# A change to a kernel

A Trainium2 kernel in raw Bass. Each change is traced through the code before it is run; then its result is given, and at the end why.

## The inputs

From the reference program:

~~~python
kernel_name = 'mk_decoder_postln_d1_seqx_r4_51a430'
~~~

The reference program's inputs, by name, type and shape:

~~~text
x: float32 [4, 1024, 256]
ctx_1024: float32 [4, 154, 256]
L0_attn_W_in: float32 [1024, 256]
L0_attn_conv_w: float32 [512, 1, 4]
L0_attn_conv_b: float32 [512]
L0_attn_W_x: float32 [33, 512]
L0_attn_A_log: float32 [512, 16]
L0_attn_D_param: float32 [512]
L0_attn_W_dt: float32 [512, 1]
L0_attn_b_dt: float32 [512]
L0_attn_W_out: float32 [256, 512]
L0_xattn_Wq: float32 [256, 16, 16]
L0_xattn_Wk: float32 [256, 16, 16]
L0_xattn_Wv: float32 [256, 16, 16]
L0_xattn_bq: float32 [16, 16]
L0_xattn_bk: float32 [16, 16]
L0_xattn_bv: float32 [16, 16]
L0_xattn_Wo: float32 [16, 16, 256]
L0_xattn_bo: float32 [256]
L0_ffn_gate_W: float32 [256, 4]
L0_ffn_gate_b: float32 [4]
L0_ffn_W1: float32 [4, 256, 256]
L0_ffn_b1: float32 [4, 256]
L0_ffn_g1: float32 [4, 256]
L0_ffn_be1: float32 [4, 256]
L0_ffn_W2: float32 [4, 256, 256]
L0_ffn_b2: float32 [4, 256]
L0_ffn_g2: float32 [4, 256]
L0_ffn_be2: float32 [4, 256]
~~~

## The kernel

This version passes the check below. Parts that the changes do not touch are left out, as marked.

~~~python
import concourse.bass as bass
from concourse import mybir
from contextlib import ExitStack
import math
import numpy as np
F32 = mybir.dt.float32
BF16 = mybir.dt.bfloat16
ALU = mybir.AluOpType
ACT = mybir.ActivationFunctionType
AX = mybir.AxisListType
P = 128
BATCH, L, DM = 4, 1024, 256
DI, NS, TAPS = 512, 16, 4
CT = DI // P
KT = DM // P
# ... lines 16 to 21 left out
CTT = TC // P
# ... lines 23 to 25 left out
LN_EPS = 1e-5
# ... lines 27 to 29 left out
NL = L // HALF
# ... lines 31 to 33 left out
G = NH // HG
# ... lines 35 to 37 left out
TG = 4
def mamba_block(nc, x, xT, w_in, w_x, w_out, par, ident_sb, ident, sel_bc, sel_p, c_dram, x1, ahead, s_ahead, ps, early, late, shared,
                w, ctxT):
    with ExitStack() as ctx:
        def sb(name, shape, dt=F32):
            return ctx.enter_context(nc.sbuf_tensor(name, shape, dt))
        def sem(name):
            return ctx.enter_context(nc.semaphore(name))
# ... lines 46 to 48 left out
        w_ssm, diag_w, xi, w_gate, xT_sb, w_x_sb = (early[n] for n in ("w_ssm", "diag_w", "xi", "w_gate", "xT", "w_x"))
        dt_sb, u_sb, c_bc = (early[n] for n in ("dt", "u", "c_bc"))
# ... lines 51 to 54 left out
        w_out_sb = sb("w_out_sb", [P, CT, DM])
# ... lines 56 to 72 left out
        parts = sb("parts", [PARTS * BC, 2, TC], BF16)
        yg = sb("yg", [P, CTT, DI])
        y_sb = sb("y_sb", [P, CTT, DI])
        zc = y_sb
        res = sb("res", [P, 2, CTT, DM])
        total = sb("total", [P, CTT])
        spread = sb("spread", [P, CTT])
        squares = relu[:, 0, :]
        mean = sb("mean", [P, CTT])
        var = sb("var", [P, CTT])
        lnv = sb("lnv", [P, CTT])
# ... lines 84 to 90 stand in the diff
        w_ps = ps[:, 7, :]
        def col(name, j, k=0):
            first, per = PAR[name]
            return par_sb[:, first + j * per + k:first + j * per + k + 1]
        s_in_w = sem("s_in_w")
        s_ident = sem("s_ident")
        s_xi = sem("s_xi")
        s_xic = sem("s_xic")
        s_halo = sem("s_halo")
        s_v = sem("s_v")
        s_gate_w = sem("s_gate_w")
        s_par_in = sem("s_par_in")
        s_wc = sem("s_wc")
        s_const = sem("s_const")
        s_xT = [sem(f"s_xT{q}") for q in range(2)]
        s_res = [sem(f"s_res{q}") for q in range(2)]
        s_cb = [[sem(f"s_cb{q}{h}") for h in range(2)] for q in range(2)]
# ... lines 108 to 114 stand in the diff
        s_silu = sem("s_silu")
        s_gate = sem("s_gate")
        s_proj = sem("s_proj")
        s_projc = sem("s_projc")
        s_split = sem("s_split")
        s_lead = sem("s_lead")
        s_step = sem("s_step")
        s_abs = sem("s_abs")
        s_sp = sem("s_sp")
        s_dt = sem("s_dt")
        s_u = sem("s_u")
# ... lines 126 to 142 left out
        s_mv = sem("s_mv")
        s_nw = sem("s_nw")
# ... lines 145 to 156 left out
        def at(i, per, more=0):
            b, r = i
            return r * per + more if b is None else b * (CPB * per) + (r * per + more)
        def shift(i, n):
            return (i[0], i[1] + n)
# ... lines 162 to 169 left out
        def turns(eng, turn):
            for r in range(NCH):
                turn((None, r), prepare=r + 1 < NCH, finish=r >= 1, settle=r >= 2)
        block = ctx.enter_context(nc.Block())
        @block.sync
        def _(sp):
# ... lines 176 to 193 left out
            def turn(i, prepare, finish, settle):
                k = shift(i, 1)
                if i[0] is not None or i[1] + 2 < NCH:
                    sp.wait_ge(s_in, at(i, 4, 4))
                    load_xT(shift(i, 2))
                if prepare:
                    load_c(k)
                if settle:
                    store_x1(shift(i, -2))
                    sp.wait_ge(s_x1[i[1] % 2], loads(shift(i, -2)))
# ... lines 204 to 234 left out
        def _(pe):
# ... lines 236 to 286 left out
            def y_back(k, t):
                if t == 0:
                    more = k[0] is not None or k[1] + 2 < NCH
                    pe.wait_ge(s_y, at(k, 16, 48))
                    pe.wait_ge(s_abs, at(k, 2 * CT, 6 * CT) if more else 2 * CT * NCH)
                    if not more:
                        pe.wait_ge(s_r, at(k, CTT, 2 * CTT))
                        pe.wait_ge(s_qc, G + 1 + 2 * (k[1] - NCH + 2))
                    if k[1] == NCH - 3:
                        pe.wait_ge(s_kp, 2)
                else:
                    pe.wait_ge(s_yc, at(k, CTT, t))
                for j in range(CT):
                    last = nc.tensor.transpose(w_ps[:, j * P:(j + 1) * P], yg[:, t, j * P:(j + 1) * P], ident_sb[:, :])
                last.then_inc(s_yb, 1)
            def out_tile(k, t):
                if t == 0:
                    pe.wait_ge(s_yc, at(k, CTT, CTT))
                else:
                    pe.wait_ge(s_r, at(k, CTT, 2 * CTT + t))
                for j in range(CT):
                    nc.tensor.matmul(w_ps[:, 0:DM], y_sb[:, t, j * P:(j + 1) * P], w_out_sb[:, j, :],
                                     start=j == 0, stop=False)
                if t == 0:
                    pe.wait_ge(s_res[k[1] % 2], loads(k))
                nc.tensor.matmul(w_ps[:, 0:DM], ident_sb[:, :], res[:, k[1] % 2, t, :], start=False, stop=True)\
                  .then_inc(s_out, 1)
# ... lines 314 to 336 left out
            def context(u):
                half, c = u // KT, u % KT
# ... lines 339 to 343 left out
                for t in range(TT // 2):
                    last = nc.tensor.matmul(w_ps[:, t * P:(t + 1) * P], stage[:, half * (TT // 2) + t, c * P:(c + 1) * P],
# ... lines 346 to 360 left out
            def query(v):
                half, g = v // G, v % G
# ... lines 363 to 368 left out
                for c in range(KT):
                    last = nc.tensor.matmul(ps[:, 7 if v < G + 3 else 4, :], w["wq"][:, c, g * P:(g + 1) * P],
                                            x1T[:, c, half * HALF:(half + 1) * HALF], start=c == 0, stop=c == KT - 1)
# ... lines 372 to 412 left out
            def round_neg(half):
                pe.wait_ge(s_max, TOP * (half + 1))
                for g in range(G):
                    for t in range(TG):
                        last = nc.tensor.transpose(ps[:, 4 + g, t * P:(t + 1) * P], neg[half][:, t * G + g, :], ident_sb[:, :])
                last.then_inc(s_mt, 1)
            def turn(i, prepare, finish, settle):
                k, last = shift(i, 1), shift(i, -1)
                work = []
                if i[1] == NCH - 2:
                    work += [(10, lambda: keys(0))]
                if i[1] == NCH - 1:
                    work += [(0, lambda: keys(1)), (1, lambda: context(0)), (2, lambda: context(1)), (2, lambda: context(2)),
                             (3, lambda: context(3)), (3, lambda: values(False)), (4, lambda: values(True))]
                    work += [(5 + v, lambda v=v: query(v)) for v in range(G + 1)]
                    work += [(14, lambda: query(G + 1)), (15, lambda: query(G + 2))]
                if prepare:
                    work += [(0, lambda: in_proj(k, 0)), (1, lambda: in_proj(k, 1)), (2, lambda: conv(k, 0)),
# ... lines 431 to 439 stand in the diff
                    elif prepare:
                        b_row(k, n + 2 - NS)
                    if n >= LAG:
                        add_state(i, n - LAG)
                    elif finish:
                        add_state(last, NS + n - LAG)
                    for place, what in work:
                        if place == n:
                            what()
            pe.sem_inc(s_r, 2 * CTT)
            first = (None, 0)
# ... lines 451 to 498 left out
            y_back(last, 0)
            round_max(3)
            y_back(last, 1)
            round_max(4)
            out_tile(last, 0)
            round_max(5)
            out_tile(last, 1)
# ... lines 506 to 512 left out
        def _(act):
# ... lines 514 to 530 left out
            def take_z(k, t):
                act.wait_ge(s_in, at(k, 4, 2 + t + 1))
                nc.scalar.activation(zc[:, t, :], w_ps[:, :], ACT.Copy).then_inc(s_zc, 1)
            def silus(k):
                q = k[1] % 2
                nc.scalar.preload_act_table_set("silu_and_others")
                act.wait_ge(s_xc, at(k, CT, CT))
                nc.scalar.activation(xs[:, q, :, :], xs[:, q, :, :], ACT.Silu).then_inc(s_silu, 1)
                act.wait_ge(s_zc, at(k, CTT, CTT))
                if k[1] == 1:
                    nc.scalar.activation(gate[:, 0, :, :], gate[:, 0, :, :], ACT.Silu).then_inc(s_gate, 1)
                act.wait_ge(s_y, at(k, 16, 16))
                nc.scalar.activation(gate[:, q, :, :], zc[:, :, :], ACT.Silu).then_inc(s_gate, 1)
                nc.scalar.preload_act_table_set("natural_log_exp_and_others")
            def copies(k):
                act.wait_ge(s_proj, at(k, 1, 1))
                nc.scalar.activation(proj[:, k[1] % 2, :], w_ps[0:PROJ, 0:TC], ACT.Copy).then_inc(s_projc, 1)
                nc.scalar.activation(lead[:, :], w_ps[0:PARTS * BC, 0:TC], ACT.Identity,
                                     scale=par_sb[0:PARTS * BC, MASKS:MASKS + 1]).then_inc(s_projc, 1)
# ... lines 550 to 563 left out
            def softplus(k):
                d = dt_sb[:, k[1] % 2, :, :]
                act.wait_ge(s_abs, at(k, 2 * CT, 2 * CT))
                nc.scalar.activation(d, d, ACT.Exp, scale=-1.0).then_inc(s_sp, 1)
                act.wait_ge(s_sp, at(k, 2, 1))
                nc.scalar.activation(d, d, ACT.Ln, bias=1.0).then_inc(s_sp, 1)
            def take_y_back(k, t):
                act.wait_ge(s_yb, at(k, CTT, t + 1))
                nc.scalar.activation(y_sb[:, t, :], w_ps[:, :], ACT.Copy).then_inc(s_yc, 1)
            def take_sum(k, t):
                act.wait_ge(s_out, at(k, CTT, t + 1))
# ... lines 575 to 594 stand in the diff
            def step(i, n):
                for j in range(CT):
                    if j == 0:
                        if n == 0:
                            act.wait_ge(s_dt, at(i, 1, 1))
                        act.wait_ge(s_scan, at(i, 2 * NS, 2 * n + 2))
                        if n >= RING or not is_first(i):
                            nc.scalar.activation(carry[:, (n - RING) % NS, :], state[:, n % RING, :, TC - 1],
                                                 ACT.Copy).then_inc(s_carry, 1)
                    nc.scalar.activation(decay[:, n % RING, j, 1:], dt_sb[:, i[1] % 2, j, 1:], ACT.Exp,
                                         scale=negA[:, j * NS + n:j * NS + n + 1]).then_inc(s_decay, 1)
            def take_context(u):
                half, c = u // KT, u % KT
                act.wait_ge(s_xt, u + 1)
                nc.scalar.activation(x1T[:, c, half * HALF:(half + 1) * HALF], w_ps[:, :], ACT.Copy).then_inc(s_xtc, 1)
            def take_keys(h):
                if h == 0:
                    act.wait_ge(s_ahead, len(ahead) * 16)
                    nc.scalar.mul(w["bqk"][:, 0:G], w["bqk"][:, 0:G], HD ** -0.5).then_inc(s_bq, 1)
                act.wait_ge(s_kv if h else s_key, 1)
                for e in range(2):
                    g = 2 * h + e
                    nc.scalar.activation(kT[:, g, :], w_ps[:, e * TC:e * TC + S], ACT.Identity,
                                         bias=w["bqk"][:, G + g:G + g + 1]).then_inc(s_kp, 1)
            def spare_keys():
                act.wait_ge(s_kp, G)
                act.wait_ge(s_clear, 1)
                for j in range(HG):
                    rows = slice(BLK * j, BLK * (j + 1))
                    nc.scalar.activation(kTr[rows, :, BLK * j:BLK * j + SR], kT[rows, :, SM:S], ACT.Copy).then_inc(s_kvc, 1)
# ... lines 625 to 632 left out
                    nc.scalar.activation(v_rem[rows, :, BLK * j:BLK * (j + 1)],
                                         w_ps[rows, 0:P].rearrange("p (g c) -> p g c", c=BLK), ACT.Copy).then_inc(s_kvc, 1)
            def take_query(v):
                half, g = v // G, v % G
                act.wait_ge(s_q, v + 1)
                if v == 0:
                    act.wait_ge(s_bq, 1)
                    act.wait_ge(s_sc, RING + (NCH - 1) * NS)
                nc.scalar.activation(qT[:, g, half * HALF:(half + 1) * HALF], ps[:, 7 if v < G + 3 else 4, :], ACT.Identity,
                                     scale=HD ** -0.5, bias=w["bqk"][:, g:g + 1]).then_inc(s_qc, 1)
            def turn(i, prepare, finish, settle):
# ... lines 644 to 659 stand in the diff
                    work.append((13, lambda: take_keys(0)))
                if i[1] == NCH - 1:
                    work += [(4, lambda: take_keys(1)), (5, lambda: take_context(0)), (6, lambda: take_context(1)),
                             (6, lambda: take_context(2)), (7, lambda: take_context(3)), (7, lambda: take_values(False)),
                             (8, lambda: take_values(True))]
                    work += [(9 + v, lambda v=v: take_query(v)) for v in range(G + 1)]
                    work += [(15, lambda: spare_keys())]
                for n in range(NS):
                    step(i, n)
                    for place, what in work:
                        if place == n:
                            what()
            act.sem_inc(s_scan, RING * 2)
            act.wait_ge(s_zero, 1)
            act.sem_inc(s_y, 32)
            act.wait_ge(s_par_in, 16)
            nc.scalar.activation(negA[:, :], par_sb[:, 0:CT * NS], ACT.Exp).then_inc(s_par, 1)
            first, last = (None, 0), (None, NCH - 1)
            nc.scalar.preload_act_table_set("silu_and_others")
            for pair in range(2):
                act.wait_ge(s_xi, pair + 1)
# ... lines 681 to 687 left out
            nc.scalar.preload_act_table_set("natural_log_exp_and_others")
            copies(first)
            act.wait_ge(s_step, 1)
            for j in range(CT):
                nc.scalar.activation(dt_sb[:, 0, j, :], bu_ps[2][:, 0:TC], ACT.Abs,
                                     scale=col("W_dt", j), bias=col("b_dt", j)).then_inc(s_abs, 1)
            act.sem_inc(s_abs, CT)
            softplus(first)
            for t, src in ((0, w_ps[:, :]), (1, y_ps[:, DI:2 * DI])):
                act.wait_ge(s_in, CTT + t + 1)
                nc.scalar.activation(gate[:, 0, t, :], src, ACT.Copy).then_inc(s_zc, 1)
# ... lines 699 to 706 stand in the diff
            take_query(G + 3)
            guess(shift(last, -1))
            take_y_back(last, 0)
            normalise(shift(last, -1))
            take_y_back(last, 1)
            for t in range(CTT):
                take_sum(last, t)
            spreads(last)
            guess(last)
            normalise(last)
        @block.gpsimd
        def _(pool):
            def make_dt(k):
                q = k[1] % 2
                pool.wait_ge(s_sp, at(k, 2, 2))
                nc.gpsimd.tensor_tensor(dt_sb[:, q, :, :], dt_sb[:, q, :, :], relu[:, :, :], ALU.add).then_inc(s_dt, 1)
# ... lines 723 to 740 left out
                nc.gpsimd.tensor_tensor(inject[:, first:last, :], first_dA[:, k[1] % 2, first:last, :],
                                        carry[:, first:last, :], ALU.mult).then_inc(s_inj, 1)
            def split(k, step):
                q = k[1] % 2
                if step == 0:
                    pool.wait_ge(s_projc, at(k, 2, 2))
                    nc.gpsimd.tensor_tensor(rest[:, :], proj[0:PARTS * BC, q, :], lead[:, :], ALU.subtract)\
                      .then_inc(s_split, 1)
                else:
                    pool.wait_ge(s_lead, at(k, 1, 1))
                    nc.gpsimd.tensor_tensor(parts[:, q, :], rest[:, :], lead[:, :], ALU.subtract).then_inc(s_split, 1)
# ... lines 752 to 776 stand in the diff
            def turn(i, prepare, finish, settle):
# ... lines 778 to 788 stand in the diff
                for n in range(NS):
                    if n % (NS // 2) == 0:
                        pool.wait_ge(s_cb[q][n // (NS // 2)], loads(i))
                    pool.wait_ge(s_scan, at(i, 2 * NS, (RING + n + 1) * 2))
                    pool.wait_ge(s_sum, at(i, NS, n + 1))
                    nc.gpsimd.tensor_tensor(state_c[:, n % RING, :, :], state[:, n % RING, :, :],
                                            c_bc[:, q, n, :].unsqueeze(1).to_broadcast([P, CT, TC]),
                                            ALU.mult).then_inc(s_sc, 1)
                    for place, what in work:
# ... lines 798 to 817 stand in the diff
        def _(dve):
            def take_y(k):
                q = k[1] % 2
                dve.wait_ge(s_sum, at(k, NS, RING + NS))
                dve.wait_ge(s_gate, at(k, 1, 1))
                if not is_first(k):
                    dve.wait_ge(s_yb, at(k, CTT, 0))
                nc.vector.tensor_tensor(yg[:, :, :], y_ps[:, :].rearrange("p (t n) -> p t n", t=CTT), gate[:, q, :, :],
                                        ALU.mult).then_inc(s_y, 16)
            def make_bu(i, n, h):
                m = 2 * n + h
# ... lines 829 to 837 left out
            def add_carry(i, n, h):
# ... lines 839 to 847 left out
                nc.vector.tensor_tensor(begin, begin, inject[:, n, 2 * h:2 * h + 2], ALU.add).then_inc(s_bu, 1)
            def scans(i, n, h):
# ... lines 850 to 855 left out
                nc.vector.tensor_tensor_scan(state[:, n % RING, pair, :].rearrange("p j n -> p (j n)"),
                                             decay[:, n % RING, pair, :].rearrange("p j n -> p (j n)"),
                                             bu_ps[m % 3][:, :], 0.0, ALU.mult, ALU.add).then_inc(s_scan, 1)
            def step(i, n, prepare, between):
# ... lines 860 to 866 left out
                elif prepare:
                    make_bu(shift(i, 1), 0, 0)
# ... lines 869 to 872 left out
                elif prepare:
                    add_carry(shift(i, 1), 0, 0)
                between(4 * n + 3)
            def turn(i, prepare, finish, settle):
                last, old = shift(i, -1), shift(i, -2)
                work = []
                if finish:
                    work += [(4 * 2 + 1, lambda: take_y(last))]
                def between(place):
                    for p, what in work:
                        if p == place:
                            what()
                for n in range(NS):
                    step(i, n, prepare, between)
# ... lines 887 to 894 left out
            def round_neg(half):
                q = qT[:, :, half * HALF:(half + 1) * HALF]
                dve.wait_ge(s_mt, half + 1)
                nc.vector.tensor_tensor(q, q, ps[:, 4:4 + G, :], ALU.subtract).then_inc(s_qm, 1)
# ... lines 899 to 912 left out
            nc.vector.tensor_tensor(rest[:, :], proj[0:PARTS * BC, 0, :], lead[:, :], ALU.subtract).then_inc(s_split, 1)
# ... lines 914 to 917 left out
            for j in range(CT):
                nc.vector.tensor_scalar(relu[:, j, :], y_ps[:, 0:TC], col("W_dt", j), col("b_dt", j),
                                        ALU.mult, ALU.add).then_inc(s_v, 1)
            dve.wait_ge(s_lead, 1)
            nc.vector.tensor_tensor(parts[:, 0, :], rest[:, :], lead[:, :], ALU.subtract).then_inc(s_split, 1)
# ... lines 923 to 925 left out
            nc.vector.scalar_tensor_tensor(out=d, in0=relu[:, :, :], scalar=0.0, in1=d, op0=ALU.max,
                                           op1=ALU.add).then_inc(s_dt, 1)
# ... lines 928 to 940 left out
def attn_ffn_block(nc, x1, ctxT, ident_sb, w, ps, late, shared, bo, g2, be2, bias_rows, before, out):
    U = G * NL
    NT = TT // TG
    with ExitStack() as ctx:
        def sb(name, shape, dt=F32):
            return ctx.enter_context(nc.sbuf_tensor(name, shape, dt))
        def sem(name):
            return ctx.enter_context(nc.semaphore(name))
# ... lines 949 to 951 left out
        g2_sb = sb("g2_sb", [P, E * DM])
        be2_sb = sb("be2_sb", [P, E * DM])
        before_sb = sb("before_sb", [P, E * E])
        biases = sb("biases", [P, 2, E * DM])
        xa = sb("xa", [P, TT, DM])
# ... lines 957 to 959 left out
        big = sb("big", [P, 2, TG, E * DM])
# ... lines 961 to 965 left out
        bo_sb = sb("bo_sb", [P, DM])
        inv = sb("inv", [P, HALF // BLK])
        stats = sb("stats2", [P, TG * E, 6])
        mean = sb("mean2", [P, TG * E])
        var = sb("var2", [P, TG * E])
        lnv = sb("lnv2", [P, TG * E])
        rstd = sb("rstd2", [P, TG * E])
        newt = sb("newt2", [P, TG * E])
# ... lines 974 to 981 left out
        acc = sb("acc", [P, TT, DM])
# ... lines 983 to 1001 left out
        s_mv = sem("a_mv")
        s_nw = sem("a_nw")
# ... lines 1004 to 1029 left out
        STB = TG * E
# ... lines 1031 to 1073 left out
        def _(pe):
            def transposes(src, bank, done):
                for u in range(NL * KT):
                    half, k = u // KT, u % KT
                    for i in range(TG):
                        last = nc.tensor.matmul(ps[:, bank + u, i * P:(i + 1) * P],
                                                src[:, half * TG + i, k * P:(k + 1) * P], ident_sb[:, :],
# ... lines 1081 to 1105 left out
            def query(b, half, g):
                v = half * G + g
# ... lines 1108 to 1111 left out
                for k in range(KT):
                    last = nc.tensor.matmul(ps[:, 4 + g, :], wq_sb[:, k, g * P:(g + 1) * P],
                                            x1T[:, k, half * HALF:(half + 1) * HALF], start=k == 0, stop=k == KT - 1)
# ... lines 1115 to 1131 left out
            def round_neg(b, half, base):
                pe.wait_ge(s_max, b * RB + HB * (half + 1))
# ... lines 1134 to 1143 left out
            def turn(b, more, tail):
                def scores(u):
                    g, half = u // NL, u % NL
                    tokens = slice(half * HALF, (half + 1) * HALF)
# ... lines 1148 to 1171 left out
                def project(t, groups):
                    for g in groups:
                        last = nc.tensor.matmul(ps[:, t % 4, 0:DM], oT[:, g, t * P:(t + 1) * P], wo_sb[:, g, :],
# ... lines 1175 to 1192 left out
                work = rounds() if more else []
                if more:
# ... lines 1195 to 1199 left out
                    for g in range(G):
                        query(b + 1, 1, g)
                        one_round(b + 1, work.pop(0), base=0)
# ... lines 1203 to 1216 left out
                for t in range(TT):
                    pe.wait_ge(s_pre, b * 2 * TT + t + 1)
                    for h in range(2):
# ... lines 1220 to 1227 left out
                        if work and 2 * t + h >= SKIP:
                            one_round(b + 1, work.pop(0))
                for what in work:
# ... lines 1231 to 1233 left out
                for n in range(NT):
# ... lines 1235 to 1245 left out
                    for i in range(TG):
                        t = n * TG + i
                        pe.wait_ge(s_pre, b * 2 * TT + (TT + t + 1))
                        for e in range(E):
                            dst = ps[:, 2 * (t % 2) + e // 2, (e % 2) * DM:(e % 2 + 1) * DM]
# ... lines 1251 to 1262 left out
        def _(act):
            def copy_transposed(b, dst, bank, ready, done):
                for u in range(NL * KT):
                    half, k = u // KT, u % KT
                    act.wait_ge(ready, b * TRB + u + 1)
                    nc.scalar.activation(dst[:, k, half * HALF:(half + 1) * HALF], ps[:, bank + u, :],
                                         ACT.Copy).then_inc(done, 1)
            def query(b, u):
                half, g = u // G, u % G
                act.wait_ge(s_q, b * U + u + 1)
                nc.scalar.activation(qT[:, g, half * HALF:(half + 1) * HALF], ps[:, 4 + g, :], ACT.Identity,
                                     scale=HD ** -0.5, bias=bqk_sb[:, g:g + 1]).then_inc(s_qc, 1)
            def guess(b, n, count=2 * TT):
                cols = count if n in (0, NORMS) else STB
                act.wait_ge(s_nw, b * NWB + (5 * n + 1))
                nc.scalar.activation(lnv[:, 0:cols], var[:, 0:cols], ACT.Ln).then_inc(s_ln, 1)
                act.wait_ge(s_ln, b * LNB + (2 * n + 1))
                nc.scalar.activation(rstd[:, 0:cols], lnv[:, 0:cols], ACT.Exp, scale=-0.5).then_inc(s_ln, 1)
            def weigh_tile(b, n, i, pairs):
                if i == 0 and 0 in pairs:
                    act.wait_ge(s_shift, b * NT + (n + 1))
                for e in pairs:
                    c = i * E + e
                    tile = big[:, n, i, e * DM:(e + 1) * DM]
# ... lines 1287 to 1290 left out
            def turn(b, more, tail):
# ... lines 1292 to 1314 left out
                for u in range(U):
                    exps(u)
                    if tail:
                        if u == 1:
                            guess(b, -1)
# ... lines 1320 to 1322 left out
                if more:
                    copy_transposed(b + 1, x1T, 4, s_xt, s_xtc)
                    guess(b, 0, cols0)
                    for u in range(U):
                        query(b + 1, u)
                else:
                    guess(b, 0, cols0)
# ... lines 1330 to 1334 left out
                for t in range(TT):
# ... lines 1336 to 1342 left out
                    if t == TG:
                        guess(b, 1)
                guess(b, 2)
                for n in range(NT):
# ... lines 1347 to 1353 left out
                    for i in range(TG):
# ... lines 1355 to 1360 left out
                        if t == TG:
                            guess(b, 3)
                        if t > TG and (t - TG - 1 < TG - 2 or not more):
                            weigh_tile(b, 0, t - TG - 1, range(E))
                if not more:
                    weigh_tile(b, 0, TG - 1, range(E))
                    guess(b, 4)
                    for i in range(SHARED):
                        weigh_tile(b, NT - 1, i, range(E))
                    guess(b, 5, TT)
# ... lines 1371 to 1373 left out
        def _(pool):
            def residual(b):
                pool.wait_ge(s_x, b * 16 + 16)
                nc.gpsimd.tensor_tensor(xa[:, :, :], xa[:, :, :], bo_sb[:, :].unsqueeze(1).to_broadcast([P, TT, DM]),
                                        ALU.add).then_inc(s_xb, 1)
# ... lines 1379 to 1381 left out
            def turn(b, more, tail):
# ... lines 1383 to 1385 left out
                for t in range(TT if more else TT - TG + SHARED):
# ... lines 1387 to 1391 left out
                    for e in range(E):
                        nc.gpsimd.tensor_tensor(acc[:, t, :], acc[:, t, :], tile[:, e * DM:(e + 1) * DM],
                                                ALU.add).then_inc(s_sum, 1)
# ... lines 1395 to 1397 left out
        def _(dve):
            def aggregate(b, n, count=STB):
                at = b * NMB + 6 * n
                m, v, w, st = mean[:, 0:count], var[:, 0:count], newt[:, 0:count], stats[:, 0:count, :]
                dve.wait_ge(s_st, b * MVB + (STB * n + (STB if n < NORMS else TT)))
                nc.vector.tensor_tensor(m, st[:, :, 1], st[:, :, 4], ALU.add).then_inc(s_mv, 1)
                nc.vector.tensor_tensor(w, st[:, :, 1], st[:, :, 4], ALU.subtract).then_inc(s_mv, 1)
                nc.vector.tensor_tensor(v, st[:, :, 2], st[:, :, 5], ALU.add).then_inc(s_mv, 1)
                dve.wait_ge(s_mv, at + 2)
                nc.vector.tensor_tensor(w, w, w, ALU.mult).then_inc(s_mv, 1)
                dve.wait_ge(s_mv, at + 3)
                nc.vector.tensor_scalar(v, v, 1.0 / DM, LN_EPS, ALU.mult, ALU.add).then_inc(s_mv, 1)
                nc.vector.tensor_scalar(m, m, 0.5, None, ALU.mult).then_inc(s_mv, 1)
                dve.wait_ge(s_mv, at + 5)
                nc.vector.scalar_tensor_tensor(out=v, in0=w, scalar=0.25, in1=v, op0=ALU.mult,
                                               op1=ALU.add).then_inc(s_nw, 1)
            def newton(b, n, cols=STB):
                at = b * NWB + 5 * n
                v, r, w = var[:, 0:cols], rstd[:, 0:cols], newt[:, 0:cols]
                dve.wait_ge(s_ln, b * LNB + (2 * n + 2))
                nc.vector.tensor_tensor(w, r, r, ALU.mult).then_inc(s_nw, 1)
                dve.wait_ge(s_nw, at + 2)
                nc.vector.tensor_tensor(w, w, v, ALU.mult).then_inc(s_nw, 1)
                dve.wait_ge(s_nw, at + 3)
                nc.vector.tensor_scalar(w, w, -0.5, 1.5, ALU.mult, ALU.add).then_inc(s_nw, 1)
                dve.wait_ge(s_nw, at + 4)
                nc.vector.tensor_tensor(r, r, w, ALU.mult).then_inc(s_nw, 1)
                dve.wait_ge(s_nw, at + 5)
            def keys_values(b, bank):
                dve.wait_ge(s_kv, b * 3 + 3)
                keys = ps[:, bank:bank + 2, :].rearrange("p a (g n) -> p (a g) n", n=256)
                nc.vector.tensor_tensor(kT[:, :, :], keys[:, :, 0:S], bqk_sb[:, G:2 * G].unsqueeze(2).to_broadcast([P, G, S]),
                                        ALU.add).then_inc(s_kvc, 1)
# ... lines 1431 to 1434 left out
                nc.vector.tensor_tensor(v_sb[:, :, :].rearrange("p h c -> p (h c)"), ps[:, bank + 2, :], bv_sb[:, :],
                                        ALU.add).then_inc(s_kvc, 1)
                for j in range(HG):
                    rows = slice(BLK * j, BLK * j + SR)
                    nc.vector.tensor_tensor(
                        v_rem[rows, :, BLK * j:BLK * (j + 1)], ps[rows, bank + 3, 0:P].rearrange("p (g c) -> p g c", c=BLK),
                        bv_sb[rows, :].rearrange("p (g j c) -> p g j c", j=HG, c=BLK)[:, :, j, :],
                        ALU.add).then_inc(s_kvc, 1)
# ... lines 1443 to 1448 left out
            def round_neg(b, half, base):
                q = qT[:, :, half * HALF:(half + 1) * HALF]
                dve.wait_ge(s_mt, b * NL + half + 1)
                nc.vector.tensor_tensor(q, q, ps[:, base:base + G, :], ALU.subtract).then_inc(s_qm, 1)
# ... lines 1453 to 1458 left out
            def measure(b, n, i, ready):
                dve.wait_ge(ready, b * TT + (TG * n + i + 1))
                for e in range(E):
                    nc.vector.bn_stats(stats[:, i * E + e, :], big[:, n, i, e * DM:(e + 1) * DM]).then_inc(s_st, 1)
            def weigh(b, n):
                newton(b, 1 + NT + n)
# ... lines 1465 to 1470 left out
                nc.vector.scalar_tensor_tensor(out=shift2[:, n, :], in0=mean[:, :], scalar=-1.0, in1=scale2[:, n, :],
                                               op0=ALU.mult, op1=ALU.mult).then_inc(s_shift, 1)
            def normalise(n, i):
                for e in range(E):
                    c = i * E + e
                    tile = big[:, n, i, e * DM:(e + 1) * DM]
                    last = nc.vector.tensor_scalar(tile, tile, mean[:, c:c + 1], rstd[:, c:c + 1],
                                                   ALU.subtract, ALU.mult)
                last.then_inc(s_n1, 1)
# ... lines 1480 to 1482 left out
            def final(b, c):
                for t in range(TT):
                    nc.vector.tensor_scalar(acc[:, t, :], acc[:, t, :], mean[:, c + t:c + t + 1],
                                            rstd[:, c + t:c + t + 1], ALU.subtract, ALU.mult).then_inc(s_fin, 1)
            def gate_scores(b):
# ... lines 1488 to 1490 left out
                nc.vector.tensor_tensor(sc[:, :, :], raw_sc[:, :, 0:E],
                                        gb_sb[:, :].unsqueeze(1).to_broadcast([P, TT, E]), ALU.add).then_inc(s_gd, 1)
            def gate_ranks(b):
# ... lines 1494 to 1501 left out
                nc.vector.tensor_tensor(wgt[:, :, :], sc[:, :, :], smax[:, :].unsqueeze(2).to_broadcast([P, TT, E]),
                                        ALU.subtract).then_inc(s_gd, 1)
# ... lines 1504 to 1509 left out
                nc.vector.tensor_tensor(flat1, flat1, flat2, ALU.add).then_inc(s_gd, 1)
                dve.wait_ge(s_gd, gd + 7)
                nc.vector.tensor_reduce(rank[:, :, :].rearrange("p t e -> p (t e)"),
                                        cmp1[:, :, :, :].rearrange("p t e f -> p (t e) f"), AX.X,
                                        ALU.add).then_inc(s_gd, 1)
            def gate_weights(b):
# ... lines 1516 to 1521 left out
                nc.vector.tensor_reduce(wsum[:, :], wgt[:, :, :], AX.X, ALU.add).then_inc(s_gd, 1)
# ... lines 1523 to 1527 left out
            def turn(b, more, tail):
                def attend(u):
                    g, half = u // NL, u % NL
                    blocks = raw[:, :].rearrange("p (k c) -> p k c", c=BLK)
                    mine = packed[:, half, :].rearrange("p (k s c) -> p k s c", s=2, c=HD)[:, :, g % 2, :]
# ... lines 1533 to 1541 left out
                    if g % 2:
                        dve.wait_ge(s_div, b * U + u + 1)
                        nc.vector.transpose(oT[:, g // 2, half * HALF:(half + 1) * HALF], packed[:, half, :]).then_inc(s_o, 1)
# ... lines 1545 to 1556 left out
                for t in range(TT):
                    dve.wait_ge(s_proj, b * TT + t + 1)
                    nc.vector.tensor_tensor(xt[:, t, :], xa[:, t, :], ps[:, t % 4, 0:DM], ALU.add).then_inc(s_r, 1)
# ... lines 1560 to 1564 left out
                newton(b, 0, cols)
                for t in range(TT):
                    nc.vector.tensor_scalar(xt[:, t, :], xt[:, t, :], mean[:, t:t + 1], rstd[:, t:t + 1],
                                            ALU.subtract, ALU.mult).then_inc(s_x2, 1)
# ... lines 1569 to 1572 left out
                work = rounds() if more else []
                for r in range(EARLY if more else 0):
                    one_round(b + 1, work.pop(0), base=0)
                gate_scores(b)
                def advance(slot):
                    if work and slot >= SKIP:
                        one_round(b + 1, work.pop(0))
                for t in range(TT):
# ... lines 1581 to 1590 left out
                    if t == TG:
                        newton(b, 1)
                    if t >= TG:
                        normalise(0, t - TG)
                while work:
# ... lines 1596 to 1598 left out
                newton(b, 2)
                for i in range(TG):
                    normalise(1, i)
# ... lines 1602 to 1605 left out
                def bias(e):
                    for t in range(TT):
                        dve.wait_ge(s_acc, b * ACB + TT * e + t + 1)
                        nc.vector.scalar_tensor_tensor(out=acc[:, t, :], in0=be2_sb[:, e * DM:(e + 1) * DM],
                                                       scalar=wgt[:, t, e:e + 1], in1=acc[:, t, :], op0=ALU.mult,
                                                       op1=ALU.add).then_inc(s_acc, 1)
# ... lines 1612 to 1619 left out
            def last_tail(b):
# ... lines 1621 to 1626 left out
                for t in range(pooled, TT):
                    i = t % TG
                    for e in range(E):
                        tile, c = big[:, NT - 1, i, e * DM:(e + 1) * DM], i * E + e
                        nc.vector.tensor_scalar(tile, tile, mean[:, c:c + 1], scale2[:, NT - 1, c:c + 1],
                                                ALU.subtract, ALU.mult).then_inc(s_tail, 1)
# ... lines 1633 to 1635 left out
                for e in range(E):
                    dve.wait_ge(s_tail, left * (E + 1 + e))
                    for t in range(pooled, TT):
                        nc.vector.tensor_tensor(acc[:, t, :], acc[:, t, :], big[:, NT - 1, t % TG, e * DM:(e + 1) * DM],
                                                ALU.add).then_inc(s_tail, 1)
# ... lines 1641 to 1646 left out
                newton(b, NORMS, TT)
# ... lines 1648 to 1652 left out
def decoder_block(nc, x, xT, w_in, w_x, w_out, par, ident, sel_bc, sel_p, ctxT, wq, wk, wv, wo, bo, bqk, bv,
                  w1, w2, gw, gb, lnp, bias_rows, g2, be2, before, out):
    c_dram = nc.dram_tensor("c_scratch", (NCH * NS, TC), F32).ap()
    x1 = nc.dram_tensor("x1_scratch", (BATCH * L, DM), F32).ap()
    channels = lambda a: a.rearrange("(k p) n -> p k n", p=P)
    with ExitStack() as ctx:
# ... lines 1659 to 1665 left out
        def views(whole, *shapes):
            made, first = [], 0
            for shape in shapes:
# ... lines 1669 to 1671 left out
                made.append(flat.rearrange(f"p ({' '.join(names)}) -> p {' '.join(names)}",
# ... lines 1673 to 1678 left out
        early = dict(zip(("diag_w", "w_ssm", "w_gate", "xT", "xi", "w_x"),
                         views(weights, (TAPS, CT, P), (KT, DI), (KT, DI), (2, KT, TC), (CT, HALO + TC), (CT, PROJ))))
        late = dict(zip(("stage", "x1T", "kT", "kTr", "v", "v_rem"),
                        views(weights, (TT, DM), (KT, L), (G, S), (G, P), (NH, BLK), (G, P))))
        late["ctx"] = ctx.enter_context(nc.sbuf_tensor("ctx_sb", [P, KT, S], F32))
        early["c_bc"], = views(c_area, (2, NS, TC))
        late["qT"], late["oT"] = views(c_area, (G, L), (G // 2, L))
        steps, = views(step_area, (2, 2, CT, TC))
        early["dt"], early["u"] = steps[:, :, 0, :, :], steps[:, :, 1, :, :]
        late["neg"], late["neg1"] = views(step_area, (TG * G, P), (TG * G, P))
        _, late["xt"] = views(step_area, (TT, DM), (TT, DM))
        w, ahead = {}, []
        for name, shape, source in (
                ("wq", [P, KT, G * P], channels(wq)), ("bqk", [P, 2 * G], bqk), ("wk", [P, KT, G * P], channels(wk)),
                ("wv", [P, KT, G * P], channels(wv)), ("bv", [P, G * P], bv.partition_broadcast(P)),
                ("wo", [P, G // 2, DM], channels(wo)), ("w1", [P, KT, E * DM], channels(w1)),
                ("w2", [P, E * KT, DM], channels(w2)), ("gw", [P, KT, BLK], channels(gw)),
# ... lines 1696 to 1698 left out
            ahead.append((w[name][tuple(slice(None) for _ in shape)], source))
        mamba_block(nc, x, xT, w_in, w_x, w_out, par, ident_sb, ident, sel_bc, sel_p, c_dram, x1, ahead, s_ahead, ps, early, late,
# ... lines 1701 to 1710 left out
    before = np.tri(E, k=-1, dtype=np.float32).reshape(E * E)
    return dict(ident=np.eye(P, dtype=np.float32), sel_bc=sel_bc, sel_p=sel_p, before=before)
def _layout(inputs):
# ... lines 1714 to 1724 left out
    x = np.asarray(inputs["x"]).reshape(BATCH * L, DM)
# ... lines 1726 to 1731 left out
    wo = xatt("Wo").reshape(G // 2, 2, HG, HD, DM).transpose(0, 2, 1, 3, 4)
    bias_rows = np.concatenate([ffn("b1").reshape(-1), ffn("b2").reshape(-1)])
    return dict(
        x=x, xT=x.T, w_in=attn("W_in").T,
        w_x=np.concatenate([w_x[:, :BC]] * PARTS + [w_x[:, BC:]], 1), w_out=attn("W_out").T, par=par,
        ctxT=np.asarray(inputs["ctx_1024"]).reshape(BATCH * S, DM).T,
        wq=heads(xatt("Wq")), wk=heads(xatt("Wk")), wv=heads(xatt("Wv")), wo=wo.reshape(NH * HD, DM), bo=xatt("bo"),
        bqk=np.concatenate([heads(xatt("bq")).reshape(G, P).T, heads(xatt("bk"), 1).reshape(G, P).T], 1),
        bv=heads(xatt("bv"), HD),
        w1=ffn("W1").transpose(1, 0, 2).reshape(DM, E * DM), w2=ffn("W2").reshape(E * DM, DM),
# ... lines 1742 to 1746 left out
def kernel(**inputs):
# ... lines 1748 to 1752 left out
    for name in _ARGS:
        a = np.ascontiguousarray(data[name])
        arrays["in_" + name] = a
        args.append(nc.dram_tensor("in_" + name, a.shape, mybir.dt.from_np(a.dtype), kind="ExternalInput").ap())
    out = nc.dram_tensor("out_x", (BATCH * L, DM), F32, kind="ExternalOutput").ap()
    decoder_block(nc, *args, out)
    r = run_bass_kernel_spmd(nc, [arrays], core_ids=[0])
    return r.results[0]["out_x"].reshape(BATCH, L, DM)
~~~

## The check

Each version is built for the chip and then run in the instruction-level simulator with its race detector on. The run must end, and the outputs must be finite and agree with the reference within bounds. A version can fail by a data race, a semaphore race, a deadlock, NaN or inf, wrong values, a read of memory that it has not written, or a refusal by the build. The simulator fills memory that was never written with NaN and refuses most reads of bytes that still belong to an earlier tile.

## Change 1, to the kernel above

~~~diff
--- before.py
+++ after.py
@@ -84,7 +84,6 @@
         rstd = sb("rstd", [P, CTT])
         newt = sb("newt", [P, CTT])
         shift_sb = sb("shift_sb", [P, CTT])
-        coef = sb("coef", [P, 5, CTT])
         b_ps = [ps[:, k, :] for k in range(2)]
         bu_ps = [ps[:, 2 + k, :] for k in range(3)]
         y_ps = ps[:, 5:5 + CTT, :].rearrange("p a n -> p (a n)")
@@ -108,7 +107,6 @@
         s_x1 = [sem(f"s_x1{q}") for q in range(2)]
         s_cst = sem("s_cst")
         s_par = sem("s_par")
-        s_coef = sem("s_coef")
         s_in = sem("s_in")
         s_xc = sem("s_xc")
         s_zc = sem("s_zc")
@@ -431,9 +429,8 @@
                              (4, lambda: conv(k, 1)), (5, lambda: z_tile(k, 0)), (6, lambda: z_tile(k, 1)),
                              (8, lambda: project(k)), (9, lambda: step_row(k))]
                 if finish:
-                    early_by = 0 if prepare else 1
-                    work += [(11 - early_by, lambda: y_back(last, 0)), (12 - early_by, lambda: y_back(last, 1)),
-                             (13 - early_by, lambda: out_tile(last, 0)), (14 - early_by, lambda: out_tile(last, 1))]
+                    work += [(10, lambda: y_back(last, 0)), (11, lambda: y_back(last, 1)),
+                             (12, lambda: out_tile(last, 0)), (13, lambda: out_tile(last, 1))]
                 for n in range(NS):
                     if n + 2 < NS:
                         b_row(i, n + 2)
@@ -575,20 +572,20 @@
                 nc.scalar.activation(res[:, k[1] % 2, t, :], w_ps[:, 0:DM], ACT.Copy,
                                      accum_out=total[:, t:t + 1]).then_inc(s_r, 1)
             def spreads(k):
-                act.wait_ge(s_mv, at(k, 2, 1))
+                act.wait_ge(s_mv, at(k, 1, 1))
                 for t in range(CTT):
                     if k[1] or t:
                         act.wait_ge(s_st, at(k, CTT, t))
                     nc.scalar.activation(squares, res[:, k[1] % 2, t, :], ACT.Square, bias=mean[:, t:t + 1],
                                          accum_out=spread[:, t:t + 1]).then_inc(s_st, 1)
             def normalise(k):
-                act.wait_ge(s_nw, at(k, 7, 7))
+                act.wait_ge(s_nw, at(k, 6, 6))
                 for t in range(CTT):
                     tile = res[:, k[1] % 2, t, :]
                     nc.scalar.activation(tile, tile, ACT.Identity, scale=rstd[:, t:t + 1],
                                          bias=shift_sb[:, t:t + 1]).then_inc(s_norm, 1)
             def guess(k):
-                act.wait_ge(s_nw, at(k, 7, 1))
+                act.wait_ge(s_nw, at(k, 6, 1))
                 nc.scalar.activation(lnv[:, :], var[:, :], ACT.Ln).then_inc(s_ln, 1)
                 act.wait_ge(s_ln, at(k, 2, 1))
                 nc.scalar.activation(rstd[:, :], lnv[:, :], ACT.Exp, scale=-0.5).then_inc(s_ln, 1)
@@ -644,16 +641,16 @@
                 k, last, old = shift(i, 1), shift(i, -1), shift(i, -2)
                 work = []
                 if settle:
-                    work += [(0, lambda: take_sum(old, 0)), (1, lambda: take_sum(old, 1)), (3, lambda: spreads(old)), (6, lambda: guess(old)),
-                             (9, lambda: normalise(old))]
+                    work += [(0, lambda: take_sum(old, 1)), (5, lambda: spreads(old)), (8, lambda: guess(old)),
+                             (13, lambda: normalise(old))]
                 if prepare:
                     work += [(3, lambda: take_xi(k, 0)), (4, lambda: take_xi(k, 1)), (5, lambda: take_conv(k, 0)), (7, lambda: take_conv(k, 1)), (8, lambda: take_z(k, 0)),
-                             (9, lambda: take_z(k, 1)), (10, lambda: silus(k)), (11, lambda: copies(k)),
+                             (9, lambda: take_z(k, 1)), (9, lambda: silus(k)), (11, lambda: copies(k)),
                              (12, lambda: terms(k, 0)), (12, lambda: terms(k, 1)), (12, lambda: terms(k, 2)),
                              (12, lambda: terms(k, 3)), (12, lambda: softplus(k)),
                              (13, lambda: next_lead(k))]
                 if finish:
-                    work += [(14, lambda: take_y_back(last, 0)), (15, lambda: take_y_back(last, 1))]
+                    work += [(13, lambda: take_y_back(last, 0)), (14, lambda: take_y_back(last, 1)), (15, lambda: take_sum(last, 0))]
                 if prepare:
                     work.append((15, lambda: first_decay(k)))
                 if i[1] == NCH - 2:
@@ -699,8 +696,7 @@
             act.sem_inc(s_dA, 1)
             act.wait_ge(s_par, 2)
             turns(act, turn)
-            for t in range(CTT):
-                take_sum(shift(last, -1), t)
+            take_sum(shift(last, -1), 1)
             take_query(G + 1)
             take_query(G + 2)
             spreads(shift(last, -1))
@@ -752,25 +748,21 @@
             def variance(k):
                 pool.wait_ge(s_norm, at(k, CTT, CTT))
                 pool.wait_ge(s_st, at(k, CTT, CTT))
-                nc.gpsimd.tensor_tensor(var[:, :], spread[:, :], per_dm, ALU.mult).then_inc(s_mv, 1)
-                pool.wait_ge(s_mv, at(k, 2, 2))
-                nc.gpsimd.tensor_tensor(var[:, :], var[:, :], eps, ALU.add).then_inc(s_nw, 1)
+                nc.gpsimd.tensor_scalar(var[:, :], spread[:, :], 1.0 / DM, LN_EPS, ALU.mult, ALU.add).then_inc(s_nw, 1)
             def centre(k):
                 pool.wait_ge(s_norm, at(k, CTT, CTT))
                 pool.wait_ge(s_r, at(k, CTT, 3 * CTT))
-                nc.gpsimd.tensor_tensor(mean[:, :], total[:, :], minus_per_dm, ALU.mult).then_inc(s_mv, 1)
+                nc.gpsimd.tensor_scalar(mean[:, :], total[:, :], -1.0 / DM, None, ALU.mult).then_inc(s_mv, 1)
             def newton(k):
                 pool.wait_ge(s_ln, at(k, 2, 2))
                 nc.gpsimd.tensor_tensor(newt[:, :], rstd[:, :], rstd[:, :], ALU.mult).then_inc(s_nw, 1)
-                pool.wait_ge(s_nw, at(k, 7, 2))
+                pool.wait_ge(s_nw, at(k, 6, 2))
                 nc.gpsimd.tensor_tensor(newt[:, :], newt[:, :], var[:, :], ALU.mult).then_inc(s_nw, 1)
-                pool.wait_ge(s_nw, at(k, 7, 3))
-                nc.gpsimd.tensor_tensor(newt[:, :], newt[:, :], half, ALU.mult).then_inc(s_nw, 1)
-                pool.wait_ge(s_nw, at(k, 7, 4))
-                nc.gpsimd.tensor_tensor(newt[:, :], one_half, newt[:, :], ALU.subtract).then_inc(s_nw, 1)
-                pool.wait_ge(s_nw, at(k, 7, 5))
+                pool.wait_ge(s_nw, at(k, 6, 3))
+                nc.gpsimd.tensor_scalar(newt[:, :], newt[:, :], -0.5, 1.5, ALU.mult, ALU.add).then_inc(s_nw, 1)
+                pool.wait_ge(s_nw, at(k, 6, 4))
                 nc.gpsimd.tensor_tensor(rstd[:, :], rstd[:, :], newt[:, :], ALU.mult).then_inc(s_nw, 1)
-                pool.wait_ge(s_nw, at(k, 7, 6))
+                pool.wait_ge(s_nw, at(k, 6, 5))
                 nc.gpsimd.tensor_tensor(shift_sb[:, :], mean[:, :], rstd[:, :], ALU.mult).then_inc(s_nw, 1)
             def clear(tile):
                 nc.gpsimd.memset(tile[:, :, :], 0.0).then_inc(s_clear, 1)
@@ -778,11 +770,13 @@
                 k, old, q = shift(i, 1), shift(i, -2), i[1] % 2
                 work = []
                 if settle:
-                    work += [(0, lambda: centre(old)), (2, lambda: variance(old)), (4, lambda: newton(old))]
+                    work += [(3, lambda: variance(old)), (6, lambda: newton(old))]
                 if prepare:
                     work += [(8, lambda: split(k, 0)), (10, lambda: make_dt(k)), (10, lambda: first_arg(k)),
                              (10, lambda: split(k, 1)), (11, lambda: make_u(k)),
                              (12, lambda: injections(k, 0, NS - RING))]
+                if finish:
+                    work.append((14, lambda: centre(shift(i, -1))))
                 work.append((4, lambda: injections(i, NS - RING, NS)))
                 if i[1] == NCH - 1:
                     work += [(1, lambda: clear(kTr)), (2, lambda: clear(v_rem)), (6, lambda: clear(neg[0]))]
@@ -798,20 +792,17 @@
                         if place == n:
                             what()
             nc.gpsimd.memset(decay[:, :, :, 0], 0.0).then_inc(s_zero, 1)
-            for c, value in enumerate((0.5, 1.5, 1.0 / DM, LN_EPS, -1.0 / DM)):
-                nc.gpsimd.memset(coef[:, c, :], value).then_inc(s_coef, 1)
-            half, one_half, per_dm, eps, minus_per_dm = (coef[:, c, :] for c in range(5))
             pool.sem_inc(s_sum, RING)
             pool.sem_inc(s_norm, CTT)
             nc.gpsimd.memset(ones[:, :], 1.0).then_inc(s_ones, 1)
-            pool.wait_ge(s_coef, 5)
             first, last = (None, 0), (None, NCH - 1)
             pool.sem_inc(s_arg, 1)
             injections(first, 0, NS - RING)
             turns(pool, turn)
             clear(neg[1])
             for k in (shift(last, -1), last):
-                centre(k)
+                if k == last:
+                    centre(k)
                 variance(k)
                 newton(k)
         @block.vector
~~~

### Trace

1. The diff, hunk by hunk.
 - SBUF `coef` [P, 5, CTT] and semaphore `s_coef` go.
 - PE `turn`: `y_back`/`out_tile` move to places 10, 11, 12, 13 in every turn. They were 11 to 14 with `prepare`, and 10 to 13 without.
 - ACT `spreads`, `normalise`, `guess`: `s_mv` goes from 2 to 1 per chunk, `s_nw` from 7 to 6.
 - ACT `turn`: `take_sum(last, 0)` moves to place 15 of the previous turn and `take_sum(old, 1)` to 0. `spreads` is at 5, `guess` 8, `normalise` 13, `silus` 9. `take_y_back` moves from 14 and 15 to 13 and 14.
 - ACT tail: only `take_sum(.., 1)` remains for chunk NCH-2.
 - Pool: `variance`, `centre`, `newton` use `tensor_scalar` with immediates; `centre` moves to place 14 of the previous turn.
 - Pool prologue and tail: the memsets and the `s_coef` wait go; `centre` runs in the tail for the last chunk only.

2. Removed names. The `half`, `one_half`, `per_dm`, `eps` and `minus_per_dm` views were read by `variance`, `centre` and `newton`; all those reads are replaced. The `half` in `query` and `context` is a local. `early_by` has no remaining printed reader.

3. Semaphore counts. `variance` increments `s_nw` once. `newton` adds five: the square, the product by `var`, the `tensor_scalar`, the product into `rstd`, and `shift_sb`. That is 6 per chunk, and the waits run 1 (in `guess`), 2, 3, 4, 5 and 6 (in `normalise`). `s_mv` is now incremented only by `centre`, once per chunk, and `spreads` waits for `at(k, 1, 1)`. The new arithmetic is `spread/DM + LN_EPS` and `-0.5*newt + 1.5`, equal to the old. Operands are SBUF F32 tiles with immediates, so GpSimd touches no PSUM. These counts agree.

4. Does the early `centre` overwrite `mean` while the older chunk uses it? It waits `s_norm` at `at(k, CTT, CTT)` = 2r+2. With the initial `pool.sem_inc(s_norm, CTT)`, this means `normalise` through chunk r-1 is complete. That follows `spreads(old)`, and the `shift_sb` product that read `mean` precedes `normalise` through `s_nw`. The `s_norm` wait closes it.

5. Does `centre(last)` at Pool place 14 block progress? It waits `s_r` = 2r+6. PE adds 4 up front, so both `take_sum` calls of chunk r are needed, the second at ACT place 0 of the next turn. ACT `step(i+1, 0)` waits `s_scan` = 32(i+1)+2, with 2*RING added up front: scans through step NS-RING of turn i. Pool has by then multiplied steps 0 to 14. The ring's depth and the DVE waits are left out; no cycle shows here.

6. PE `out_tile(last, 1)` at place 13 waits `s_r` = 2r+5, met by `take_sum(last, 0)` at ACT place 15. That call needs `out_tile(last, 0)` at PE place 12, which needs both `take_y_back` calls at ACT places 13 and 14. The order is consistent provided those `take_y_back` calls can proceed.

7. `y_back(k, 0)` in an ordinary turn waits `s_abs` = 4r+12 with k = i-1, that is 4(i+2), so `terms(i+1)` must have finished. Those are at ACT place 12, in front of `take_y_back` at 13. `terms` reads `step_row`, issued at PE place 9, ahead of place 10. Ordinary turns pass this point.

8. The special turn i = NCH-2. Here last = NCH-3, and `y_back` has `if k[1] == NCH - 3: pe.wait_ge(s_kp, 2)`. Who raises `s_kp`? The printed increments are in `take_keys`, two per call. `take_keys(0)` is added on ACT by `work.append((13, lambda: take_keys(0)))`, under `if i[1] == NCH - 2`.

9. The order inside ACT place 13. The loop is `for place, what in work: if place == n: what()`, so entries of one place run in list order. The list is built from `settle`, `prepare`, `finish`, the second `prepare`, then the NCH-2 branch. Place 13 therefore runs `normalise(old)`, `next_lead(k)`, `take_y_back(last, 0)`, `take_keys(0)`. Before the change `take_y_back(last, 0)` stood at 14, after `take_keys(0)`.

10. Following that order. `take_y_back(last, 0)` waits `s_yb` at `at(k, CTT, 1)`, raised only by `last.then_inc(s_yb, 1)` at the end of `y_back(last, 0)`, with the previous chunks supplying 2r. PE place 10 runs `keys(0)` first, as its entry is first in the list, then `y_back(last, 0)`, which stops for `s_kp` >= 2. ACT takes its stream in order (the Trainium skill's PSUM page calls the ScalarE queue strict FIFO), so `take_keys(0)` cannot pass the waiting `take_y_back`. PE waits on ACT and ACT waits on PE.

11. Could other increments give `s_kp` its 2 earlier? `spare_keys` waits `s_kp` at `G`, with G = 4: `take_keys` indexes g = 2h+e from 0 to 3. Two calls give exactly 4, so no initial credit fits that wait. The cycle stands.

12. The last turn repeats it. For k = NCH-2, `y_back` waits `s_qc` >= G+1 = 5. The fifth `take_query` (v = 4) is at ACT place 9+4 = 13, listed after `take_y_back(last, 0)`. This is a second cycle, met later.

13. Weighing. The statistics rewrite and the moved `centre` close on `s_norm`, `s_nw` and `s_mv`. The move of `take_y_back(last, 0)` to ACT place 13 puts it ahead of `take_keys(0)`, on which its producer depends. That is fixed by program order on both engines and holds on every schedule. The forecast is a deadlock in turn NCH-2, between PE at `s_kp` and ACT at `s_yb`.

Verdict before the run: it deadlocks (chance of passing: 3 in 100).

### Result

The version deadlocked.

~~~text
DeadlockException: Deadlock detected!
simulate(): machine quiescent with 52 timeline(s) still parked — deadlock:
  core 0 I-12192: parked on SemWait { wait: SyncWait { sync_type: semaphore, id: 150, ant_name: Some("s_b"), wait_mode: sem_ge_imm, wait_value: Some(238), wait_reg: None }, receive_overhead_ns: 11 }
  core 0 I-255: parked on SemWait { wait: SyncWait { sync_type: semaphore, id: 170, ant_name: Some("s_norm"), wait_mode: sem_ge_imm, wait_value: Some(30), wait_reg: None }, receive_overhead_ns: 0 }
  core 0 I-4032: parked on SemWait { wait: SyncWait { sync_type: semaphore, id: 106, ant_name: Some("a_kp"), wait_mode: sem_ge_imm, wait_value: Some(2), wait_reg: None }, receive_overhead_ns: 29 }
~~~

## Trying a fix

Steps 8 to 12 found this fault. PE stuck at place 10 of turn NCH-2 has issued b_row 12 as the 237th, matching `s_b` 238. `s_norm` 30 is likely the store of chunk 13, beyond the 28 reached. `a_kp` belongs to the unstarted attention block.

~~~diff
--- before.py
+++ after.py
@@ -650,15 +650,16 @@
                              (12, lambda: terms(k, 3)), (12, lambda: softplus(k)),
                              (13, lambda: next_lead(k))]
+                if i[1] == NCH - 2:
+                    work.append((13, lambda: take_keys(0)))
+                if i[1] == NCH - 1:
+                    work += [(9 + v, lambda v=v: take_query(v)) for v in range(G + 1)]
                 if finish:
                     work += [(13, lambda: take_y_back(last, 0)), (14, lambda: take_y_back(last, 1)), (15, lambda: take_sum(last, 0))]
                 if prepare:
                     work.append((15, lambda: first_decay(k)))
-                if i[1] == NCH - 2:
-                    work.append((13, lambda: take_keys(0)))
                 if i[1] == NCH - 1:
                     work += [(4, lambda: take_keys(1)), (5, lambda: take_context(0)), (6, lambda: take_context(1)),
                              (6, lambda: take_context(2)), (7, lambda: take_context(3)), (7, lambda: take_values(False)),
                              (8, lambda: take_values(True))]
-                    work += [(9 + v, lambda v=v: take_query(v)) for v in range(G + 1)]
                     work += [(15, lambda: spare_keys())]
                 for n in range(NS):
~~~

At ACT place 13, `take_keys(0)` and the fifth `take_query` now run before `take_y_back(last, 0)`, so `s_kp` reaches 2 and `s_qc` reaches 5 before ACT waits on `s_yb`. All places, counts and allocations stay the same. The unseen waits of `keys` and `query`, and the drained tail with `centre` at Pool place 14, were not reached by the failed run and could hide a second fault. The printed waits there close, so a pass is more likely than not. Chance of passing: 77 in 100.

The patched version passed the check.

The run confirms that putting `take_keys(0)` and the fifth `take_query` ahead of `take_y_back(last, 0)` cures both cycles; neither move was run alone. No place changes, and nothing of the change is given up. "`a_kp` belongs to the unstarted attention block" is likely false: value 2 fits `pe.wait_ge(s_kp, 2)` in `y_back`. The try's "were not reached by the failed run" is too wide: the wait for `s_kp` stands behind `keys(0)` in PE's order, so on that reading the failed run had passed `keys(0)`, and `centre` at Pool place 14 had run in earlier turns. What PE and ACT did not reach is the `query` calls, the last turn and the tail. The `s_b` and `s_norm` readings rest on left-out lines. The patched version was not run on a chip.

## Why change 1 failed

The rule comes from the code: a wait must not stand, in its own engine's order, before the increment its producer needs. Before the change, places 13 and 14 kept `take_keys(0)` and `take_query(G)` ahead of `take_y_back(last, 0)`; at one shared place only list order decides. The Trainium skill's PSUM page calls the ScalarE queue strict FIFO, so a chip would hang too (not run).

The trace in hindsight. The outcome was reached by the right cause. Steps 8 to 10 decided it. Step 7's figures are false: `CT = DI // P` is 512 / 128 = 4, so `at(k, 2 * CT, 6 * CT)` is 8r+24, that is 8(i+2), and not 4r+12. Its conclusion that `terms(i+1)` must have finished still follows.

Step 12's second cycle was not reached by the failing run; the patched version removes it by listing the `take_query` entries before `take_y_back(last, 0)`. Step 5 rested on DVE waits and a ring depth that are left out. Step 10 took TensorE's stop from `y_back`, with the body of `keys` unprinted. The passing run supports steps 3 and 4 on the recounted semaphores and the early `centre`.

To carry over. When work is moved between numbered places of a per-engine schedule, check what already sits at the new place and in which list order ties run; then see whether the moved wait's producer needs an increment that now comes later on the same engine.
